# Software-DMA pacing, gather order and on-chip buffer placement in a raw Bass graph-attention and layer-norm kernel

A Trainium2 kernel in raw Bass, reviewed for correctness before it was run.

## The reference

~~~python
import numpy as np
import jax
import jax.numpy as jnp
def _softmax(x, axis=-1):
    return jax.nn.softmax(x, axis=axis)
def _gelu(x):
    return jax.nn.gelu(x, approximate=True)
def _silu(x):
    return jax.nn.silu(x)
def _sigmoid(x):
    return jax.nn.sigmoid(x)
def _layernorm(x, axis=-1, eps=1e-05):
    m = jnp.mean(x, axis=axis, keepdims=True)
    v = jnp.var(x, axis=axis, keepdims=True)
    return (x - m) / jnp.sqrt(v + eps)
def _scatter_add(tgt, idx, src, axis=0):
    return tgt.at[idx].add(src)
def _segment_sum(src, seg, n):
    return jax.ops.segment_sum(src, seg, n)
kernel_name = 'mk_gnn_resnorm_d1_gnn_r64_372df4'
def setup_inputs(seed: int=0):
    np.random.seed(seed)
    _w = jnp.asarray
    def _rec_inputs():
        import jax
        import jax.numpy as jnp
        _gk = jax.random.key(seed)
        x = -0.000202 + 1 * jax.random.normal(jax.random.fold_in(_gk, 1), (100000, 128), jnp.float32)
        src = jax.random.randint(jax.random.fold_in(_gk, 2), (25000,), 0, 100000, jnp.int32)
        dst = jax.random.randint(jax.random.fold_in(_gk, 3), (25000,), 0, 100000, jnp.int32)
        _o = jnp.argsort(dst, stable=True)
        src = src[_o]
        dst = dst[_o]
        edge_attr_3 = 0.00011001 + 1.00018 * jax.random.normal(jax.random.fold_in(_gk, 11), (25000, 3), jnp.float32)
        edge_weight1 = jax.random.uniform(jax.random.fold_in(_gk, 13), (25000, 1), jnp.float32, 0.0, 1)
        node_vec = jax.random.uniform(jax.random.fold_in(_gk, 14), (100000,), jnp.float32, 0.0, 0.999973)
        return (x, src, dst, edge_attr_3, edge_weight1, node_vec)
    x, src, dst, edge_attr_3, edge_weight1, node_vec = _rec_inputs()
    def _L0_gnn_setup():
        import jax, jax.numpy as jnp
        import numpy as np
        N_NODES = 50000
        N_EDGES = 25000
        HIDDEN = 128
        SPATIAL = 3
        SCORE_HIDDEN = 128
        EPS = 1e-12
        key = jax.random.key(seed)
        ks = jax.random.split(key, 12)
        s = 0.02
        return {'h': jax.random.normal(ks[0], (N_NODES, HIDDEN), dtype=jnp.float32), 'edge_index': jax.random.randint(ks[1], (2, N_EDGES), 0, N_NODES, dtype=jnp.int64), 'rel_pos': jax.random.normal(ks[2], (N_EDGES, SPATIAL), dtype=jnp.float32), 'distance': jax.random.uniform(ks[3], (N_EDGES, 1), dtype=jnp.float32), 'node_weight': jax.random.uniform(ks[4], (N_NODES,), dtype=jnp.float32), 'W1': jax.random.normal(ks[5], (2 * HIDDEN + SPATIAL + 1, SCORE_HIDDEN), dtype=jnp.float32) * s, 'b1': jnp.zeros((SCORE_HIDDEN,), dtype=jnp.float32), 'W2': jax.random.normal(ks[6], (SCORE_HIDDEN, SCORE_HIDDEN), dtype=jnp.float32) * s, 'b2': jnp.zeros((SCORE_HIDDEN,), dtype=jnp.float32), 'W3': jax.random.normal(ks[7], (SCORE_HIDDEN, 1), dtype=jnp.float32) * s, 'b3': jnp.zeros((1,), dtype=jnp.float32), 'Wv': jax.random.normal(ks[8], (HIDDEN, HIDDEN), dtype=jnp.float32) * s}
    _L0_gnn_all = _L0_gnn_setup()
    _L0_gnn_in = {k: v for k, v in _L0_gnn_all.items() if k in ('W1', 'b1', 'W2', 'b2', 'W3', 'b3', 'Wv')}
    del _L0_gnn_all
    return {'x': x, 'src': src, 'dst': dst, 'edge_attr_3': edge_attr_3, 'edge_weight1': edge_weight1, 'node_vec': node_vec, 'L0_gnn_W1': _L0_gnn_in['W1'], 'L0_gnn_b1': _L0_gnn_in['b1'], 'L0_gnn_W2': _L0_gnn_in['W2'], 'L0_gnn_b2': _L0_gnn_in['b2'], 'L0_gnn_W3': _L0_gnn_in['W3'], 'L0_gnn_b3': _L0_gnn_in['b3'], 'L0_gnn_Wv': _L0_gnn_in['Wv']}
def reference(x, src, dst, edge_attr_3, edge_weight1, node_vec, L0_gnn_W1, L0_gnn_b1, L0_gnn_W2, L0_gnn_b2, L0_gnn_W3, L0_gnn_b3, L0_gnn_Wv):
    import jax
    import jax.numpy as jnp
    def _L0_gnn_ref(h, edge_index, rel_pos, distance, node_weight, W1, b1, W2, b2, W3, b3, Wv):
        import jax, jax.numpy as jnp
        import numpy as np
        N_NODES = 50000
        N_EDGES = 25000
        HIDDEN = 128
        SPATIAL = 3
        SCORE_HIDDEN = 128
        EPS = 1e-12
        num_nodes = h.shape[0]
        dst, src = (edge_index[0], edge_index[1])
        edge_feat = jnp.concatenate([h[dst], h[src], rel_pos, distance], axis=-1)
        x = jax.nn.silu(edge_feat @ W1 + b1)
        x = jax.nn.silu(x @ W2 + b2)
        scores = (x @ W3 + b3)[:, 0]
        mx = jax.ops.segment_max(scores, dst, num_segments=num_nodes)
        exp_scores = jnp.exp(scores - mx[dst])
        den = jax.ops.segment_sum(exp_scores, dst, num_segments=num_nodes)
        alpha = exp_scores / (den[dst] + EPS)
        msg = h[src] @ Wv * (alpha * node_weight[src])[:, None]
        out = jax.ops.segment_sum(msg, dst, num_segments=num_nodes)
        return h + out
    edge_index = jnp.stack([src, dst])
    x = _layernorm(x + _L0_gnn_ref(x, edge_index, edge_attr_3, edge_weight1, node_vec, L0_gnn_W1, L0_gnn_b1, L0_gnn_W2, L0_gnn_b2, L0_gnn_W3, L0_gnn_b3, L0_gnn_Wv), axis=-1)
    return x
_drawn_inputs = setup_inputs
def setup_inputs(seed=0):
    import zlib
    import numpy as np
    out = dict(_drawn_inputs(seed))
    spreads = {'L0_gnn_b1': (0.0, 2.0), 'L0_gnn_b2': (0.0, 2.0)}
    factors = {'edge_attr_3': 25.245,
     'edge_weight1': 64.0,
     'node_vec': 3.821,
     'L0_gnn_W1': 8.0,
     'L0_gnn_W2': 22.713,
     'L0_gnn_W3': 8.0}
    for name, (base, spread) in spreads.items():
        noise = np.random.default_rng([zlib.crc32(name.encode()), seed]).standard_normal(out[name].shape)
        drawn = base * np.exp(spread * noise) if base else spread * noise
        out[name] = jnp.asarray(drawn.astype(out[name].dtype))
    for name, factor in factors.items():
        out[name] = (out[name] * factor).astype(out[name].dtype)
    return out
~~~

## The kernel before

This version failed with a semaphore race:

~~~text
SemaphoreRace: Pool (I-861) waits for semaphore $159 hs_in1 >= 32, which can be met by Pool (I-849) (incremented it to 16), Pool (I-852) (incremented it to 32) and also by Pool (I-855) (incremented it to 48), Pool (I-858) (incremented it to 64): on hardware the wait may pass after either.
~~~

Parts that the change does not touch are left out, as marked.

~~~python
from contextlib import ExitStack
import concourse.bass as bass
from concourse import mybir
F32 = mybir.dt.float32
BF16 = mybir.dt.bfloat16
I32 = mybir.dt.int32
ALU = mybir.AluOpType
ACT = mybir.ActivationFunctionType
P = 128
N = 100000
E = 25000
H = 128
TPG = 4
GE = TPG * P
G = -(-E // GE)
EP = G * GE
T = G * TPG
XW = H + 1
RW = 2 * H
BR = 16
BN = P * BR
NB = -(-N // BN)
LASTROW = N - BN
HS_RING, EF_RING, REC_RING, R_RING, X_RING = 6, 4, 3, 12, 4
HK_SEMS, SC_SEMS, Y_SEMS, FAR_RING = 16, 8, 4, 4
ACT_ROWS = 13
BATCH = 4
BT = BATCH * TPG
NBATCH = -(-G // BATCH)
Z_LAG, M_LAG = 9, 8
LAST_STEP = 64
SORTW = 256
SROWS = EP // SORTW
PADV = 3.0e38
HALFN, POSB, NEGB = 50000, 37200, 62799
IDBITS = 15
SORT_STEPS = "s" * 91 + "f" + "s" * 6 + "f" + "s" * 8 + "f" + "s" * 7 + "f" + "s" * 8 + "ffsfs"
SORT_FIRST, SORT_EACH = 8, 3
STEPS = 13
EPS_LN = 1e-5
EPS_DEN = 1e-12
FAR = -1.0e38
SKIP = float(1 << 20)
MAGIC = float(0x5F3759DF)
FLAT = (T + BT) * P
assert SROWS * SORTW == EP and T <= SORTW and EP < 1 << IDBITS and SROWS < P
assert (HALFN - POSB) >> 8 > 0 and NEGB < 255 << 8 and N - POSB < 255 << 8 and (NEGB - HALFN + 1) >> 8 > 0
def sort_plan():
    plan, flips, at = [], [], 0
    while at < len(SORT_STEPS):
        n = 0
        while at + n < len(SORT_STEPS) and n < (SORT_FIRST if len(plan) < 2 else SORT_EACH):
            n += 1
            if SORT_STEPS[at + n - 1] == "f":
                flips.append(len(plan))
                break
        plan.append(n)
        at += n
    return plan, flips
SORT_PLAN, FLIP_TURNS = sort_plan()
TABLE_TURN = len(SORT_PLAN)
HK_FROM = TABLE_TURN + 1
LEAD = 8
REST = 20
B0 = G + 1
assert TABLE_TURN + 1 < G and len(FLIP_TURNS) == 7
def dense_plan():
    first = [1 + 3 * j for j in range(16)]
    return first + [B0 + (k * 9) // 8 for k in range(NB - len(first))]
DSTEP = dense_plan()
SC_FROM = DSTEP[-1] - B0 + 5
def pool_plan():
    order = []
    for g in range(G):
        order.append(("hs", g))
        if g >= HK_FROM:
            order.append(("hk", g - HK_FROM))
    hk, r, sc = G - HK_FROM, 0, 0
    while hk < LEAD:
        order.append(("hk", hk))
        hk += 1
    while r < G or sc < G:
        if r < G:
            order.append(("r", r))
            r += 1
        if hk < G:
            order.append(("hk", hk))
            hk += 1
        elif sc < G and r >= min(SC_FROM, G):
            order.append(("sc", sc))
            sc += 1
    return order
def group_tiles(b):
    return min(BT, T - b * BT)
def gnn_kernel(nc, x, xw, snd_nat, rcv_nat, id_nat, signs, iota, ef_flat, w1, b1, w2, b2, w3, b3, wv, eye, out):
    rec_d = nc.dram_tensor("rec_d", (EP, RW), F32).ap()
    ef_d = nc.dram_tensor("ef_d", (36, EP), BF16).ap()
    far_d = nc.dram_tensor("far_d", (1, FLAT + P), BF16).ap()
    cont_d = nc.dram_tensor("cont_d", (1, FLAT + P), BF16).ap()
    fixi_d = nc.dram_tensor("fixi_d", (1, T), F32).ap()
    fara_d = nc.dram_tensor("fara_d", (1, T), F32).ap()
    part_d = nc.dram_tensor("part_d", (4, NBATCH * BT), F32).ap()
    yf_d = nc.dram_tensor("yf_d", (T, H), F32).ap()
    yl_d = nc.dram_tensor("yl_d", (T, H), F32).ap()
    with ExitStack() as ctx:
        def sb(name, shape, dt=F32):
            return ctx.enter_context(nc.sbuf_tensor(name, shape, dt))
        def sem(name):
            return ctx.enter_context(nc.semaphore(name))
        ident = sb("ident", [P, P])
        ident16 = sb("ident16", [P, P], BF16)
        w1a = sb("w1a", [P, H])
        wsv = sb("wsv", [P, RW])
        w2s = sb("w2s", [P, H])
        wz = sb("wz", [P, 2 * BT - 1])
        w36 = sb("w36", [36, H], BF16)
        bcol = sb("bcol", [P, 3])
        snd_t = sb("snd_t", [P, T], I32)
        id_t = sb("id_t", [P, T], I32)
        kg_t = sb("kg_t", [P, T], I32)
        sidx_t = sb("sidx_t", [P, T], I32)
        kcol = sb("kcol", [P, T])
        kcol16 = sb("kcol16", [P, T], BF16)
        fixi = sb("fixi", [P, 2], I32)
        hk = sb("hk", [P, G, TPG, H])
        region = sb("region", [P, R_RING * TPG * RW])
        xin = sb("xin", [P, X_RING, BR, H])
        hkT = sb("hkT", [P, 2, GE])
        x1 = sb("x1", [P, GE])
        x2 = sb("x2", [P, GE])
        m_q = sb("m_q", [P, 2, TPG, P])
        far = sb("far", [BT, FAR_RING, P + 1], BF16)
        cont = sb("cont", [BT, FAR_RING, P], BF16)
        soft = sb("soft", [BT, 6, P])
        acol = sb("acol", [P, 2, BT])
        part4 = sb("part4", [BT, NBATCH, 4])
        dst = sb("dst", [P, BR, 3])
        drs = sb("drs", [P, 2, 2, BR])
        est = sb("est", [P, 2, BT, 3])
        ers = sb("ers", [P, 2, 2, BT])
        cwd = sb("cwd", [P, 3, BR])
        cwe = sb("cwe", [P, 3, BT])
        rr = region[:].rearrange("p (r q w) -> p r q w", r=R_RING, q=TPG)
        at = [0]
        def part(size):
            at[0] += size
            return region[:, at[0] - size:at[0]]
        hs = part(HS_RING * TPG * XW).rearrange("p (r q w) -> p r q w", r=HS_RING, q=TPG)
        hsT = part(2 * GE).rearrange("p (r e) -> p r e", r=2)
        rec = part(REC_RING * TPG * RW).rearrange("p (r q w) -> p r q w", r=REC_RING, q=TPG)
        ef = part(EF_RING * GE // 2).bitcast(BF16).rearrange("p (r e) -> p r e", r=EF_RING)
        sort_a = part(SORTW)
        sort_b = part(SORTW)
        row = {n: part(SORTW) for n in ("key", "id", "next", "neg", "mul", "start", "sidx", "kg", "pos", "seg", "zero")}
        row_i = part(SORTW).bitcast(I32)
        far16 = part(SORTW // 2).bitcast(BF16)
        cont16 = part(SORTW // 2).bitcast(BF16)
        edge = part(32)
        assert at[0] <= R_RING * TPG * RW, at[0]
        hflat = hk[:].rearrange("p g q h -> p (g q h)")
        taken = [0]
        def early(size):
            taken[0] += size
            return hflat[:, taken[0] - size:taken[0]]
        efc = early(4 * T)
        efr = early(4 * T)
        efp = early(6 * T).bitcast(BF16).rearrange("p (n e) -> p n e", n=3)
        wp = early(3 * H // 2).bitcast(BF16).rearrange("p (n h) -> p n h", n=3)
        wc = early(H)
        wr = early(H)
        rcv_t = early(T).bitcast(I32)
        idrel = early(T)
        sgn = early(8)
        lane = early(SORTW)
        key_f = early(T)
        neg_f = early(T)
        sgn_f = early(T)
        m_i = early(T).bitcast(I32)
        id_i = early(T).bitcast(I32)
        xflat = xin[:].rearrange("p r b h -> p (r b h)")
        used = [0]
        def late(size):
            used[0] += size
            return xflat[:, used[0] - size:used[0]]
        fm = late(4 * T).rearrange("p (k t) -> p k t", k=4)
        fara = late(T)
        cm = late(T + 1)
        cd = late(T + 1)
        cy = late(T + 1)
        fe = late(4 * T).rearrange("p (k t) -> p k t", k=4)
        fv = late(T)
        fw = late(T)
        yfix = late(2 * H).rearrange("p (k h) -> p k h", k=2)
        yrow = late(4 * H).rearrange("p (k h) -> p k h", k=4)
        fixf = late(2)
        bank = [ctx.enter_context(nc.psum_tensor(f"bank{n}", [P, GE], F32)) for n in range(8)]
        S = {n: sem(n) for n in (
            "snd_in", "t_in", "w_in", "wz_in", "wp_ready", "w36_in", "efp_ready", "efp_out", "setup", "consts",
            "T_ready", "hsT_ready", "AM_ready", "rec01", "rec23",
            "flip_ready", "flip_done", "tab_ready", "rows_ready", "rows_out", "fix_in",
            "hkT_done", "hkT_ready", "mm1_done", "x1_ready", "mm2_done", "x2_ready", "score_done", "s_taken",
            "d_ready", "p_ready", "alpha_ready", "alphaT_done", "acol_ready", "krow_ready", "m_ready", "z_ready", "y_done",
            "y_stats", "chain_e", "res_ready", "dstats", "chain_d", "norm_a", "norm_d", "dense_written",
            "parts_ready", "parts_out", "fix_ready", "fixT_done", "fexp_ready", "fexp_done", "fixY_ready", "fixY_done",
            "fix_stats", "chain_f", "fix_res", "fix_out")}
        hs_in = [sem(f"hs_in{r}") for r in range(HS_RING)]
        ef_in = [sem(f"ef_in{r}") for r in range(EF_RING)]
        rec_out = [sem(f"rec_out{r}") for r in range(REC_RING)]
        r_in = [sem(f"r_in{r}") for r in range(R_RING)]
        hk_in = [sem(f"hk_in{r}") for r in range(HK_SEMS)]
        far_in = [sem(f"far_in{r}") for r in range(FAR_RING)]
        x_in = [sem(f"x_in{r}") for r in range(X_RING)]
        stored = [sem(f"stored{r}") for r in range(X_RING)]
        y_out = [sem(f"y_out{r}") for r in range(Y_SEMS)]
        scattered = [sem(f"scattered{r}") for r in range(SC_SEMS)]
        block = ctx.enter_context(nc.Block())
        def wait(eng, s, n):
            if n > 0:
                eng.wait_ge(S[s], n)
        def wait_ring(eng, ring, i, per):
            if i >= 0:
                eng.wait_ge(ring[i % len(ring)], (i // len(ring) + 1) * per)
        def pair(j, q):
            return bank[2 + 2 * (j % 2) + q // 2][:].rearrange("p (two w) -> p two w", two=2)
        def blocks(u):
            return [j for j in range(NB) if DSTEP[j] == u]
        def rows_of(j):
            first = min(j * BN, LASTROW)
            return slice(first, first + BN)
        def batch_of(g):
            return g // BATCH
        def batch_end(b):
            return min(b * BATCH + BATCH, G) - 1
        def chain_turn(b):
            return batch_end(b) + Z_LAG + 1
        def res_turn(g):
            return max(chain_turn(batch_of(g)) + 1 + g % BATCH, g + Z_LAG + BATCH + 1)
        @block.sync
        def _(sp):
            sp.dma_start(snd_t[:], snd_nat).then_inc(S["snd_in"], 16)
            for to, frm in ((efc, ef_flat), (rcv_t, rcv_nat), (idrel, id_nat), (sgn, signs),
                            (lane, iota.to_broadcast((P, SORTW))), (wc[0:4], w1[2 * H:, :])):
                sp.dma_start(to, frm).then_inc(S["t_in"], 16)
            for to, frm in ((ident[:], eye), (w1a[:], w1[0:H, :]), (wsv[:, 0:H], w1[H:2 * H, :]), (w2s[:], w2),
                            (wsv[:, H:RW], wv), (bcol[:, 0:1], b1.rearrange("o h -> h o")),
                            (bcol[:, 1:2], b2.rearrange("o h -> h o")), (bcol[:, 2:3], b3.rearrange("o h -> h o"))):
                sp.dma_start(to, frm).then_inc(S["w_in"], 16)
            sp.wait_ge(S["consts"], 1)
            sp.dma_start(wz[:, BT - 1:BT], w3).then_inc(S["wz_in"], 16)
            def load_block(j):
                wait_ring(sp, stored, j - X_RING, 16)
                sp.dma_start(xin[:, j % X_RING], x[rows_of(j), :].rearrange("(p r) h -> p r h", p=P)
                             ).then_inc(x_in[j % X_RING], 16)
            def store_block(j):
                wait(sp, "norm_a", j + 1)
                wait(sp, "norm_d", j + 1)
                if j == NB - 1:
                    wait_ring(sp, stored, j - 1, 16)
                sp.dma_start(out[rows_of(j), :].rearrange("(p r) h -> p r h", p=P), xin[:, j % X_RING]
                             ).then_inc(stored[j % X_RING], 16)
            def dense(u):
                for j in blocks(u - 2):
# ... lines 263 to 265 left out
            def load_ef(g):
                wait(sp, "AM_ready", 2 * (g - EF_RING + 1))
                sp.dma_start(ef[0:36, g % EF_RING, :], ef_d[:, g * GE:(g + 1) * GE]).then_inc(ef_in[g % EF_RING], 16)
            for j in blocks(1):
                load_block(j)
            sp.wait_ge(S["wp_ready"], 1)
            for i in range(3):
                for k in range(3):
                    sp.dma_start(w36[12 * i + 4 * k:12 * i + 4 * k + 4, :], wp[0:4, k, :]).then_inc(S["w36_in"], 16)
            sp.wait_ge(S["efp_ready"], 1)
            for i in range(3):
                for k in range(3):
                    sp.dma_start(ef_d[12 * i + 4 * k:12 * i + 4 * k + 4, :].rearrange("f (q e) -> (f q) e", q=32),
                                 efp[:, i, :]).then_inc(S["efp_out"], 16)
            sp.wait_ge(S["efp_out"], 144)
            for g in range(2):
                load_ef(g)
            def write_rec(j):
                wait(sp, "rec01", j + 1)
                wait(sp, "rec23", j + 1)
                sp.dma_start(rec_d[j * GE:(j + 1) * GE, :].rearrange("(q p) w -> p q w", p=P), rec[:, j % REC_RING]
                             ).then_inc(rec_out[j % REC_RING], 16)
            def sorted_rows():
                sp.wait_ge(S["rows_ready"], 1)
# ... lines 290 to 300 left out
            for i in range(B0):
                if 2 <= i:
                    write_rec(i - 2)
                if i + 2 < G:
                    load_ef(i + 2)
                if i == TABLE_TURN:
                    sorted_rows()
                dense(i)
            write_rec(G - 1)
            sp.wait_ge(S["rows_out"], 64)
            for b in range(2):
                load_far(b)
            def store_y(g):
                wait(sp, "y_done", g + 1)
                wait_ring(sp, y_out, g - Y_SEMS, 32)
                for to, p in ((yf_d, 0), (yl_d, P - 1)):
                    sp.dma_start(to[g * TPG:(g + 1) * TPG, :].rearrange("(o q) h -> o q h", o=1), hk[p:p + 1, g]
                                 ).then_inc(y_out[g % Y_SEMS], 16)
            for s in range(LAST_STEP):
                if 0 <= s - Z_LAG - 1 < G:
                    store_y(s - Z_LAG - 1)
                if s % BATCH == 0 and 2 <= s // BATCH < NBATCH:
                    load_far(s // BATCH)
                dense(B0 + s)
                if B0 + s == DSTEP[-1] + 3:
                    for r in range(X_RING):
                        sp.wait_ge(stored[r], 16 * len(range(r, NB, X_RING)))
                    sp.sem_inc(S["dense_written"], 1)
            sp.dma_start(fara, fara_d.to_broadcast((P, T))).then_inc(S["fix_in"], 16)
            for k, (first, n) in enumerate(((0, P), (P, T - P))):
                sp.dma_start(fixf[0:n, k:k + 1], fixi_d[0:1, first:first + n].rearrange("o t -> t o")).then_inc(S["fix_in"], 16)
            sp.wait_ge(S["parts_ready"], 1)
            for k in range(4):
                sp.dma_start(part_d[k:k + 1, :].rearrange("o (b i) -> i (o b)", i=BT), part4[:, :, k],
                             allow_slow_non_contiguous=True).then_inc(S["parts_out"], 16)
            sp.wait_ge(S["parts_out"], 64)
            for k in range(4):
                sp.dma_start(fm[:, k, :], part_d[k:k + 1, 0:T].to_broadcast((P, T))).then_inc(S["fix_in"], 16)
            for r in range(Y_SEMS):
                sp.wait_ge(y_out[r], 32 * len(range(r, G, Y_SEMS)))
            for k, frm in ((0, yf_d), (2, yl_d)):
                sp.dma_start(yrow[:, k, :], frm[0:P, :]).then_inc(S["fix_in"], 16)
                sp.dma_start(yrow[0:T - P, k + 1, :], frm[P:T, :]).then_inc(S["fix_in"], 16)
        @block.gpsimd
        def _(pool):
            def gather(to, frm, index, done):
                pool.indirect_dma_start(out=to, out_offset=None, in_=frm,
                                        in_offset=bass.IndirectOffsetOnAxis(ap=index, axis=0)).then_inc(done, 16)
            def scatter(frm, index, done):
                pool.indirect_dma_start(out=out, out_offset=bass.IndirectOffsetOnAxis(ap=index, axis=0),
                                        in_=frm, in_offset=None, bounds_check=N - 1, oob_is_err=False).then_inc(done, 16)
            def landed(kind, g, short=0):
                ring = {"hs": hs_in, "hk": hk_in, "r": r_in, "sc": scattered}[kind]
                pool.wait_ge(ring[g % len(ring)], (g // len(ring) + 1) * 16 * TPG - 16 * short)
            pool.wait_ge(S["snd_in"], 16)
            plan = pool_plan()
            for n, (kind, g) in enumerate(plan):
                if n % 2 == 0 and 0 < n < len(plan) - REST:
                    landed(*plan[n - 1], short=2)
                if kind == "hs":
                    wait(pool, "rec23", g - HS_RING + 1)
                    wait(pool, "rec01", g - HS_RING + 1)
                    for q in range(TPG):
                        t = g * TPG + q
                        gather(hs[:, g % HS_RING, q, :], xw, snd_t[:, t:t + 1], hs_in[g % HS_RING])
                elif kind == "hk":
                    if g == 0:
                        pool.wait_ge(S["tab_ready"], 1)
                        pool.wait_ge(S["efp_out"], 144)
                        pool.wait_ge(S["w36_in"], 144)
                    wait_ring(pool, hk_in, g - HK_SEMS, 16 * TPG)
                    for q in range(TPG):
                        t = g * TPG + q
                        gather(hk[:, g, q, :], x, kg_t[:, t:t + 1], hk_in[g % HK_SEMS])
                elif kind == "r":
                    if g == 0:
                        for r in range(REC_RING):
                            pool.wait_ge(rec_out[r], 16 * len(range(r, G, REC_RING)))
                        pool.wait_ge(S["rows_out"], 64)
                    wait(pool, "z_ready", g - R_RING + 1)
                    for q in range(TPG):
                        t = g * TPG + q
                        gather(rr[:, g % R_RING, q, :], rec_d, id_t[:, t:t + 1], r_in[g % R_RING])
                else:
                    if g == 0:
                        pool.wait_ge(S["dense_written"], 1)
                    wait(pool, "res_ready", g + 1)
                    wait_ring(pool, scattered, g - SC_SEMS, 16 * TPG)
                    for q in range(TPG):
                        t = g * TPG + q
                        scatter(hk[:, g, q, :], sidx_t[:, t:t + 1], scattered[g % SC_SEMS])
            pool.wait_ge(S["fix_res"], 1)
            for k in range(2):
                scatter(yfix[:, k, :], fixi[:, k:k + 1], S["fix_out"])
            for r in range(SC_SEMS):
                pool.wait_ge(scattered[r], 16 * TPG * len(range(r, G, SC_SEMS)))
            pool.wait_ge(S["fix_out"], 32)
        @block.scalar
        def _(act):
            def norm(u, lo, hi):
                for j in blocks(u - 1):
                    if lo == 0:
                        wait(act, "chain_d", (j + 1) * STEPS)
                    for n in range(lo, hi):
                        ins = nc.scalar.activation(xin[:, j % X_RING, n, :], xin[:, j % X_RING, n, :], ACT.Identity,
                                                   bias=drs[:, j % 2, 1, n:n + 1], scale=drs[:, j % 2, 0, n:n + 1])
                    if hi == ACT_ROWS:
                        ins.then_inc(S["norm_a"], 1)
            for i in range(B0):
                if i < G:
                    wait(act, "T_ready", i + 1)
                    wait(act, "AM_ready", 2 * (i - 1))
                    nc.scalar.activation(hsT[:, i % 2, :], bank[i % 2][:], ACT.Copy).then_inc(S["hsT_ready"], 1)
                norm(i, 0, 6)
                if i >= 1:
                    j = i - 1
                    wait_ring(act, rec_out, j - REC_RING, 16)
                    wait(act, "AM_ready", 2 * j + 1)
                    nc.scalar.activation(rec[:, j % REC_RING, 0:2, 0:H], pair(j, 0)[:, :, 0:H], ACT.Copy)
                    for q in range(2):
                        ins = nc.scalar.activation(rec[:, j % REC_RING, q, H:RW], pair(j, 0)[:, q, H:RW], ACT.Identity,
                                                   scale=hs[:, j % HS_RING, q, H:H + 1])
                    ins.then_inc(S["rec01"], 1)
                norm(i, 6, ACT_ROWS)
            for s in range(LAST_STEP):
                if s < G:
                    wait(act, "hkT_done", s + 1)
                    wait(act, "mm1_done", s - 1)
                    nc.scalar.activation(hkT[:, s % 2, :], bank[0][:], ACT.Copy).then_inc(S["hkT_ready"], 1)
                norm(B0 + s, 0, 4)
                if 0 <= s - 2 < G:
                    wait(act, "mm2_done", s - 1)
                    wait(act, "score_done", s - 2)
                    nc.scalar.activation(x2[:], bank[2][:], ACT.Silu, bias=bcol[:, 1:2]).then_inc(S["x2_ready"], 1)
                norm(B0 + s, 4, 8)
                if 0 <= s - 1 < G:
                    wait(act, "mm1_done", s)
                    wait(act, "mm2_done", s - 1)
                    nc.scalar.activation(x1[:], bank[1][:], ACT.Silu, bias=bcol[:, 0:1]).then_inc(S["x1_ready"], 1)
                for b in range(NBATCH):
# ... lines 441 to 445 left out
                for g in range(G):
                    if res_turn(g) == s:
# ... lines 448 to 450 left out
                        for q in range(TPG):
                            n = (g % BATCH) * TPG + q
                            ins = nc.scalar.activation(hk[:, g, q, :], hk[:, g, q, :], ACT.Identity,
                                                       scale=ers[:, b % 2, 0, n:n + 1], bias=ers[:, b % 2, 1, n:n + 1])
                        ins.then_inc(S["res_ready"], 1)
# ... lines 456 to 463 left out
        def _(pe):
            pe.wait_ge(S["w_in"], 128)
            pe.wait_ge(S["wz_in"], 16)
            pe.wait_ge(S["consts"], 2)
            pe.wait_ge(S["w36_in"], 144)
            def flip(n):
                pe.wait_ge(S["flip_ready"], n + 1)
# ... lines 471 to 476 left out
                elif n == 5:
                    pe.transpose(bank[7][:, 0:1], row["neg"][0:1, 0:P], ident[0:1, 0:1])
                    ins = pe.transpose(bank[7][:, 1:2], row["neg"][0:1, P:2 * P], ident[0:1, 0:1])
                else:
                    for k, name in enumerate(("id", "kg", "sidx", "seg")):
                        for h in range(2):
# ... lines 483 to 486 left out
            for i in range(B0):
                if i < G:
                    wait_ring(pe, hs_in, i, 16 * TPG)
                    wait(pe, "hsT_ready", i - 1)
                    for q in range(TPG):
                        ins = pe.transpose(bank[i % 2][:, q * P:(q + 1) * P], hs[:, i % HS_RING, q, 0:H], ident[:])
                    ins.then_inc(S["T_ready"], 1)
                if i >= 1:
# ... lines 495 to 499 left out
                    for q in range(TPG):
                        to = bank[2 + 2 * (j % 2) + q // 2][:, (q % 2) * RW:(q % 2) * RW + RW]
                        pe.matmul(to, hsT[:, j % 2, q * P:(q + 1) * P], wsv[:], start=True, stop=False, skip_group_check=True)
                        ins = pe.matmul(to[:, 0:H], ef[0:36, j % EF_RING, q * P:(q + 1) * P], w36[:], start=False, stop=True,
                                        skip_group_check=True)
                        if q % 2:
# ... lines 506 to 512 left out
            for s in range(LAST_STEP):
                if s < G:
                    wait_ring(pe, hk_in, s, 16 * TPG)
                    wait(pe, "hkT_ready", s)
                    for q in range(TPG):
                        ins = pe.transpose(bank[0][:, q * P:(q + 1) * P], hk[:, s, q, :], ident[:])
                    ins.then_inc(S["hkT_done"], 1)
                g = s - Z_LAG
                if 0 <= g < G:
                    wait(pe, "m_ready", g + 1)
                    wait(pe, "y_done", g - 1)
                    for q in range(TPG):
                        ins = pe.matmul(bank[5 + g % 2][:, q * P:(q + 1) * P], m_q[:, g % 2, q, :], rr[:, g % R_RING, q, H:RW],
                                        start=True, stop=True)
                    ins.then_inc(S["z_ready"], 1)
                g = s - 3
                if 0 <= g < G:
# ... lines 530 to 532 left out
                    for q in range(TPG):
                        n = (g % BATCH) * TPG + q
                        ins = pe.matmul(bank[3][0:BT, 0:P], wz[:, BT - 1 - n:2 * BT - 1 - n], x2[:, q * P:(q + 1) * P],
                                        start=(n == 0), stop=(last and q == TPG - 1), skip_group_check=True)
                    ins.then_inc(S["score_done"], 1)
                g = s - 2
# ... lines 539 to 543 left out
                if 0 <= g < G:
                    wait(pe, "hkT_ready", g + 1)
                    wait_ring(pe, r_in, g, 16 * TPG)
                    wait(pe, "x1_ready", g)
                    pe.matmul(bank[1][:], w1a[:], hkT[:, g % 2, :], start=True, stop=False, skip_group_check=True)
                    for q in range(TPG):
                        ins = pe.matmul(bank[1][:, q * P:(q + 1) * P], rr[:, g % R_RING, q, 0:H], ident[:], is_transpose=True,
                                        start=False, stop=(q == TPG - 1), skip_group_check=True)
                    ins.then_inc(S["mm1_done"], 1)
# ... lines 553 to 575 left out
        def _(dve):
            vec = nc.vector
            count = [0]
            def link(ins):
                count[0] += 1
                ins.then_inc(S["setup"], 1)
                dve.wait_ge(S["setup"], count[0])
            vec.memset(wz[:], 0.0).then_inc(S["consts"], 1)
            vec.memset(part4[:], 0.0)
            vec.memset(row["zero"], 0.0)
            vec.memset(cwd[:], 1.0)
            link(vec.memset(cwe[:], 1.0))
            dve.wait_ge(S["t_in"], 96)
            def split(src, rest, to):
                link(vec.tensor_copy(to[:, 0, :], src))
# ... lines 591 to 594 left out
            split(wc[0:4], wr[0:4], wp[0:4])
            dve.sem_inc(S["wp_ready"], 1)
            split(efc, efr, efp)
            dve.sem_inc(S["efp_ready"], 1)
            dve.wait_ge(S["w_in"], 128)
            vec.tensor_copy(ident16[:], ident[:])
            link(vec.tensor_scalar(wsv[:, H:RW], wsv[:, H:RW], 0.5, None, ALU.mult))
            dve.sem_inc(S["consts"], 1)
            def sort():
                vec.tensor_copy(id_i, idrel)
# ... lines 605 to 622 left out
                def turned_stage(frm, to, k, j):
                    (lo, hi), (tlo, thi) = two(frm, j), two(to, j)
                    for w in (0, 1):
                        up, dn = (v.rearrange("p (m d n) j -> p m d n j", d=2, n=k // (2 * j)) for v in (lo, hi))
                        tup, tdn = (v.rearrange("p (m d n) j -> p m d n j", d=2, n=k // (2 * j)) for v in (tlo, thi))
                        vec.tensor_tensor(tup[:, :, w], up[:, :, w], dn[:, :, w], ALU.max if w else ALU.min)
                        ins = vec.tensor_tensor(tdn[:, :, w], up[:, :, w], dn[:, :, w], ALU.min if w else ALU.max)
                    link(ins)
                flips = [0]
# ... lines 632 to 635 left out
                k = 2
                while k <= SORTW:
                    j = k // 2
                    while j:
                        if k < SORTW:
                            turned_stage(frm, to, k, j)
                        else:
                            stage(frm, to, j)
                        frm, to = to, frm
# ... lines 645 to 647 left out
                for m in range(1, 8):
                    link(vec.tensor_scalar(to, frm, sgn[:, m:m + 1], None, ALU.mult))
                    frm, to = to, frm
                    if m <= 5:
# ... lines 652 to 658 left out
                        frm, to = to, frm
                    else:
                        for back in range(2):
                            if frm is not sort_b:
# ... lines 663 to 675 left out
                    j = SORTW // 2
                    while j:
                        stage(frm, to, j)
                        frm, to = to, frm
# ... lines 680 to 774 left out
            def more(n=1):
                while n and running:
                    if next(running[0], "over") == "over":
                        running.pop(0)
                    else:
                        n -= 1
            def dense_stats(u):
                for j in blocks(u):
                    wait_ring(dve, x_in, j, 16)
                    for n in range(0, BR, 2):
                        ins = vec.bn_stats(dst[:, n:n + 2, :].rearrange("p j w -> p (j w)"),
                                           xin[:, j % X_RING, n:n + 2, :].rearrange("p j h -> p h j"))
                        more()
                    ins.then_inc(S["dstats"], 1)
# ... lines 789 to 792 left out
            def dense_norm(u):
                for j in blocks(u - 1):
                    wait(dve, "chain_d", (j + 1) * STEPS)
                    for n in range(ACT_ROWS, BR):
                        ins = vec.tensor_scalar(xin[:, j % X_RING, n, :], xin[:, j % X_RING, n, :],
                                                drs[:, j % 2, 0, n:n + 1], drs[:, j % 2, 1, n:n + 1], ALU.mult, ALU.add)
                        more()
                    ins.then_inc(S["norm_d"], 1)
            network = sort()
            for i in range(B0):
                steps = SORT_PLAN[i] if i < len(SORT_PLAN) else 0
                dense_norm(i)
                dense_stats(i)
# ... lines 806 to 811 left out
                if i >= 1:
                    j = i - 1
                    wait_ring(dve, rec_out, j - REC_RING, 16)
                    wait(dve, "AM_ready", 2 * j + 2)
                    w = hs[:, j % HS_RING, 2:4, H:H + 1].to_broadcast((P, 2, H))
                    vec.tensor_copy(rec[:, j % REC_RING, 2:4, 0:H], pair(j, 2)[:, :, 0:H])
                    ins = vec.tensor_tensor(rec[:, j % REC_RING, 2:4, H:RW], pair(j, 2)[:, :, H:RW], w, ALU.mult)
                    ins.then_inc(S["rec23"], 1)
                more(99)
            def softmax_first(b):
                n, r = group_tiles(b), b % FAR_RING
                sc, mf, d = soft[0:n, 0, :], soft[0:n, 1, :], soft[0:n, 2, :]
                wait(dve, "score_done", batch_end(b) + 1)
                wait(dve, "alphaT_done", b)
                vec.tensor_scalar(sc, bank[3][0:n, 0:P], bcol[0:n, 2:3], None, ALU.add).then_inc(S["s_taken"], 1)
                more()
                wait_ring(dve, far_in, b, 32)
                dve.wait_ge(S["s_taken"], b + 1)
                link(vec.tensor_tensor_scan(mf, far[0:n, r, 0:P], sc, 0.0, ALU.add, ALU.max))
                link(vec.tensor_tensor_scan(soft[0:n, 4, :][:, ::-1], far[0:n, r, 1:P + 1][:, ::-1], mf[:, ::-1], 0.0, ALU.add, ALU.max))
                vec.tensor_tensor(d, sc, soft[0:n, 4, :], ALU.subtract).then_inc(S["d_ready"], 1)
                vec.tensor_copy(part4[0:n, b, 0:2], soft[0:n, 4, 0:P:P - 1])
            def softmax_second(b):
# ... lines 835 to 854 left out
            def rows(g):
                b = batch_of(g)
                wait(dve, "z_ready", g + 1)
                flat = hk[:, g].rearrange("p q h -> p (q h)")
                vec.tensor_tensor(flat, bank[5 + g % 2][:], flat, ALU.add).then_inc(S["y_done"], 1)
                more(2)
                dve.wait_ge(S["y_done"], g + 1)
                for q in range(0, TPG, 2):
                    n = (g % BATCH) * TPG + q
                    ins = vec.bn_stats(est[:, b % 2, n:n + 2, :].rearrange("p j w -> p (j w)"),
                                       hk[:, g, q:q + 2, :].rearrange("p j h -> p h j"))
                    more()
                ins.then_inc(S["y_stats"], 1)
            for s in range(LAST_STEP):
                u = B0 + s
                dense_norm(u)
                for b in range(NBATCH):
                    if chain_turn(b) == s:
                        def gate(b=b):
                            wait(dve, "res_ready", batch_end(b - 2) + 1 if b >= 2 else 0)
                        running.append(chain(("y_stats", batch_end(b) + 1), group_tiles(b), est[:, b % 2], ers[:, b % 2], cwe,
                                             "chain_e", b * STEPS, gate))
# ... lines 877 to 933 left out
def kernel(x, src, dst, edge_attr_3, edge_weight1, node_vec, L0_gnn_W1, L0_gnn_b1, L0_gnn_W2, L0_gnn_b2, L0_gnn_W3,
# ... lines 935 to 973 left out
    for name, a in arrays.items():
        a = np.ascontiguousarray(a)
        feed[f"in_{name}"] = a
        args.append(nc.dram_tensor(f"in_{name}", a.shape, mb.dt.from_np(a.dtype), kind="ExternalInput").ap())
    out = nc.dram_tensor("out_rows", (N, H), mb.dt.float32, kind="ExternalOutput").ap()
# ... lines 979 to 982 left out
~~~

## The change

The Pool queue should keep gathering without stopping for partly completed groups. Pacing on data arrival is replaced by a small `memset` into `idle` and a wait on its own semaphore, and the final waits for the output scatters move to the Sync engine. The sender-row ring `hs` grows to twelve groups and moves into the tail of `hk`, which is free until late, and the record ring grows to four. All `hk` gathers now come after the `hs` gathers, ten of them ahead of the record gathers, and the sort gets one more long turn early on.

~~~diff
--- before.py
+++ after.py
@@ -20,9 +20,9 @@
 BR = 16
 BN = P * BR
 NB = -(-N // BN)
 LASTROW = N - BN
-HS_RING, EF_RING, REC_RING, R_RING, X_RING = 6, 4, 3, 12, 4
+HS_RING, EF_RING, REC_RING, R_RING, X_RING = 12, 4, 4, 12, 4
 HK_SEMS, SC_SEMS, Y_SEMS, FAR_RING = 16, 8, 4, 4
 ACT_ROWS = 13
 BATCH = 4
 BT = BATCH * TPG
@@ -34,9 +34,9 @@
 PADV = 3.0e38
 HALFN, POSB, NEGB = 50000, 37200, 62799
 IDBITS = 15
 SORT_STEPS = "s" * 91 + "f" + "s" * 6 + "f" + "s" * 8 + "f" + "s" * 7 + "f" + "s" * 8 + "ffsfs"
-SORT_FIRST, SORT_EACH = 8, 3
+SORT_FIRST, SORT_LONG, SORT_EACH = 8, 3, 3
 STEPS = 13
 EPS_LN = 1e-5
 EPS_DEN = 1e-12
 FAR = -1.0e38
@@ -48,9 +48,9 @@
 def sort_plan():
     plan, flips, at = [], [], 0
     while at < len(SORT_STEPS):
         n = 0
-        while at + n < len(SORT_STEPS) and n < (SORT_FIRST if len(plan) < 2 else SORT_EACH):
+        while at + n < len(SORT_STEPS) and n < (SORT_FIRST if len(plan) < SORT_LONG else SORT_EACH):
             n += 1
             if SORT_STEPS[at + n - 1] == "f":
                 flips.append(len(plan))
                 break
@@ -58,10 +58,10 @@
         at += n
     return plan, flips
 SORT_PLAN, FLIP_TURNS = sort_plan()
 TABLE_TURN = len(SORT_PLAN)
-HK_FROM = TABLE_TURN + 1
-LEAD = 8
+HK_FROM = G
+LEAD = 10
 REST = 20
 B0 = G + 1
 assert TABLE_TURN + 1 < G and len(FLIP_TURNS) == 7
 def dense_plan():
@@ -139,14 +139,14 @@
         est = sb("est", [P, 2, BT, 3])
         ers = sb("ers", [P, 2, 2, BT])
         cwd = sb("cwd", [P, 3, BR])
         cwe = sb("cwe", [P, 3, BT])
+        idle = sb("idle", [P, 1])
         rr = region[:].rearrange("p (r q w) -> p r q w", r=R_RING, q=TPG)
         at = [0]
         def part(size):
             at[0] += size
             return region[:, at[0] - size:at[0]]
-        hs = part(HS_RING * TPG * XW).rearrange("p (r q w) -> p r q w", r=HS_RING, q=TPG)
         hsT = part(2 * GE).rearrange("p (r e) -> p r e", r=2)
         rec = part(REC_RING * TPG * RW).rearrange("p (r q w) -> p r q w", r=REC_RING, q=TPG)
         ef = part(EF_RING * GE // 2).bitcast(BF16).rearrange("p (r e) -> p r e", r=EF_RING)
         sort_a = part(SORTW)
@@ -157,8 +157,9 @@
         cont16 = part(SORTW // 2).bitcast(BF16)
         edge = part(32)
         assert at[0] <= R_RING * TPG * RW, at[0]
         hflat = hk[:].rearrange("p g q h -> p (g q h)")
+        hs = hflat[:, G * GE - HS_RING * TPG * XW:].rearrange("p (r q w) -> p r q w", r=HS_RING, q=TPG)
         taken = [0]
         def early(size):
             taken[0] += size
             return hflat[:, taken[0] - size:taken[0]]
@@ -194,9 +195,9 @@
         yrow = late(4 * H).rearrange("p (k h) -> p k h", k=4)
         fixf = late(2)
         bank = [ctx.enter_context(nc.psum_tensor(f"bank{n}", [P, GE], F32)) for n in range(8)]
         S = {n: sem(n) for n in (
-            "snd_in", "t_in", "w_in", "wz_in", "wp_ready", "w36_in", "efp_ready", "efp_out", "setup", "consts",
+            "snd_in", "t_in", "idled", "w_in", "wz_in", "wp_ready", "w36_in", "efp_ready", "efp_out", "setup", "consts",
             "T_ready", "hsT_ready", "AM_ready", "rec01", "rec23",
             "flip_ready", "flip_done", "tab_ready", "rows_ready", "rows_out", "fix_in",
             "hkT_done", "hkT_ready", "mm1_done", "x1_ready", "mm2_done", "x2_ready", "score_done", "s_taken",
             "d_ready", "p_ready", "alpha_ready", "alphaT_done", "acol_ready", "krow_ready", "m_ready", "z_ready", "y_done",
@@ -340,24 +341,25 @@
                 sp.wait_ge(y_out[r], 32 * len(range(r, G, Y_SEMS)))
             for k, frm in ((0, yf_d), (2, yl_d)):
                 sp.dma_start(yrow[:, k, :], frm[0:P, :]).then_inc(S["fix_in"], 16)
                 sp.dma_start(yrow[0:T - P, k + 1, :], frm[P:T, :]).then_inc(S["fix_in"], 16)
+            for r in range(SC_SEMS):
+                sp.wait_ge(scattered[r], 16 * TPG * len(range(r, G, SC_SEMS)))
+            sp.wait_ge(S["fix_out"], 32)
         @block.gpsimd
         def _(pool):
             def gather(to, frm, index, done):
                 pool.indirect_dma_start(out=to, out_offset=None, in_=frm,
                                         in_offset=bass.IndirectOffsetOnAxis(ap=index, axis=0)).then_inc(done, 16)
             def scatter(frm, index, done):
                 pool.indirect_dma_start(out=out, out_offset=bass.IndirectOffsetOnAxis(ap=index, axis=0),
                                         in_=frm, in_offset=None, bounds_check=N - 1, oob_is_err=False).then_inc(done, 16)
-            def landed(kind, g, short=0):
-                ring = {"hs": hs_in, "hk": hk_in, "r": r_in, "sc": scattered}[kind]
-                pool.wait_ge(ring[g % len(ring)], (g // len(ring) + 1) * 16 * TPG - 16 * short)
             pool.wait_ge(S["snd_in"], 16)
             plan = pool_plan()
             for n, (kind, g) in enumerate(plan):
                 if n % 2 == 0 and 0 < n < len(plan) - REST:
-                    landed(*plan[n - 1], short=2)
+                    nc.gpsimd.memset(idle[:], 0.0).then_inc(S["idled"], 1)
+                    pool.wait_ge(S["idled"], n // 2)
                 if kind == "hs":
                     wait(pool, "rec23", g - HS_RING + 1)
                     wait(pool, "rec01", g - HS_RING + 1)
                     for q in range(TPG):
@@ -391,11 +393,8 @@
                         scatter(hk[:, g, q, :], sidx_t[:, t:t + 1], scattered[g % SC_SEMS])
             pool.wait_ge(S["fix_res"], 1)
             for k in range(2):
                 scatter(yfix[:, k, :], fixi[:, k:k + 1], S["fix_out"])
-            for r in range(SC_SEMS):
-                pool.wait_ge(scattered[r], 16 * TPG * len(range(r, G, SC_SEMS)))
-            pool.wait_ge(S["fix_out"], 32)
         @block.scalar
         def _(act):
             def norm(u, lo, hi):
                 for j in blocks(u - 1):
~~~

## The check

The check is the build for the chip, then a run in the instruction-level simulator with its race detector on. The run must end, and the outputs must be finite and agree with the reference within bounds. The ways it can end:

A. it passes
B. a data race: two accesses to the same memory (SBUF, PSUM or DRAM) that nothing orders, a PSUM bank conflict among them
C. a semaphore race: a wait that different increments can meet, or an increment or clear that is not ordered with a wait and can change what the wait sees
D. deadlock or hang: instructions wait on each other for ever, whether the build finds the cycle, the simulator stops, or the run times out
E. NaN or inf turns up in an output or on the way
F. wrong values: finite, but they differ from the reference by more than the check allows
G. a read of memory that was never written or still holds another tile's data, or an access out of bounds
H. the build refuses the kernel: no space, an operand or instruction that the hardware rules do not allow, or a check of the builder such as low-precision accumulation
I. the chip stops the program with an error

## The review, before the run

**Pacing semaphore.** The old fault was a wait for 32 of the 64 that four unordered gathers add. `landed` is gone. Now each even `n` from 2 issues `memset(idle[:], 0.0).then_inc(S["idled"], 1)` and waits for `n // 2`. At n=2 the count is 1, at n=4 it is 2. One increment is outstanding at a time, and each write of `idle` is finished before the next. Safe.

**`hs` ring.** Group g reuses the slot of g-12. Pool waits `rec23` and `rec01` >= g-11, which is group g-12 finished. Both counts follow `AM_ready`, hence PE's transposes and its `hs_in` wait for a full 64. Old reads and old landings are ordered, and no later increment can meet an earlier wait. Safe.

**`hs` inside `hk`.** This aliasing is the main new hazard.
- With G=49, `hk` has 25088 floats per partition. `hs` takes 12\*4\*129 = 6192 of them, from 18896, so it overlaps `hk` groups 36 to 48.
- The visible `early` parts sum to 4828 floats, so they do not touch `hs`.
- `HK_FROM = G` issues no `hk` gather among the `hs` ones. The lead is groups 0 to 9, floats 0 to 5119: clear of `hs`, but over `early`.
- The lead waits for `tab_ready`, `efp_out` and `w36_in`, which cover the sort, the `efp` stores and the `wp` copies.
- Group 10 comes after r group 0, which waits for every `rec_out`. Each record store waited for `rec01` and `rec23`, so every `hs` reader is done long before group 36. Safe.

**Region.** Without `hs` the parts are 1024+4096+1024+512+2816+256+128+128+32 = 10016, under 12288. The r gathers over it wait for all `rec_out` and for `rows_out` >= 64. Safe.

**Record ring.** ACT and DVE both use `wait_ring(..., rec_out, j - REC_RING, 16)`, and Pool's totals are computed from `REC_RING`. Stores sharing a semaphore are four apart and ordered through ACT and DVE. Safe.

**Order and deadlock.**
- The plan is hs 0..48, hk 0..9, then r k with hk 10+k.
- r 12 needs `z_ready` 1, which PE reaches at step 9 with hk 9. That gather is already issued.
- In general r 12+k needs PE step 9+k, while hk is issued through 21+k.
- `hk_in` reuse waits for the group sixteen back.
- `SC_FROM` is 41. Scatter 0 waits for `dense_written`, which Sync raises at step 39 and which needs no r past 40. No cycle.

**Sort plan.** Three turns of eight leave 67 steps: 22 turns of three, then `sf`. `TABLE_TURN` goes from 43 to 41, still with seven flips, so the assert holds. Flip turns are recorded from the same plan. At Sync's turn 41, DVE needs ef group 40 and `rec_out` of group 36, both issued earlier. Safe as far as the shown lines go.

**Final waits.** Sync waits for the full totals on `scattered` and for 32 on `fix_out`. All those increments come from Pool, which does not wait on Sync's tail. Safe.

**Space.** SBUF adds up to about 209,000 bytes per partition, against roughly 212,992 after the scratch given on the Trainium skill's SBUF page. Named semaphores go from 123 to 131. With `hs_in1` at $159 that ends near $230. Fits.

**Numerics and uninitialised reads.** No arithmetic changes. Each `hk` group and each `rr` slot is fully gathered before PE reads it.

**Least trust.** Pool no longer observes arrivals between pairs of groups. Up to 19 groups, 76 gathers, may be unproven at the end of the lead, and more later. The `hs` ring, `hk_in` and `z_ready` still bound this. Using the carveout on the Trainium skill's DMA and hang pages, about nine descriptors per engine per gather comes to roughly 900, which appears to fit. The left-out sort and flip code is the other unknown, along with anything later that the earlier failure kept from being checked.

Chances: A 75%, B 7%, C 5%, D 5%, E 1%, F 3%, G 1%, H 2%, I 1%.

Forecast: A

## The result

The version passed the check. It also gave the right result on a Trainium2 chip.

## Why

The recorded failure pins down one point. In the earlier version, at n=2, `landed(*plan[n - 1], short=2)` waited for hs group 1 at 64 - 32 = 32. Four gathers that nothing orders each add 16 to that semaphore, so a 32 does not say which of them, if any, has landed in full. The tool named that wait: `hs_in1 >= 32`, which increments to 16, 32, 48 and 64 could all take part in meeting.

**Pacing.** The wait is now on `idled`, which only Pool's own memset increments, by 1. The plan has 4 × 49 = 196 entries, so even n from 2 to 174 gives 87 memsets. Each is followed by `pool.wait_ge(S["idled"], n // 2)`, and n // 2 equals the number issued so far. No second increment is in flight at any wait. A wait of n // 2 + 1 would have hung at n=2.

**Gather counts.** The remaining waits on gather semaphores in the printed lines ask for a full group. PE waits `wait_ring(pe, hs_in, i, 16 * TPG)`. Group g+12, which uses the same semaphore and slot, is issued only after `rec23` and `rec01` reach g+1, so PE has already passed the wait for g. Both waits are needed. ACT reads the weight column for q 0 and 1, DVE for q 2 and 3, and dropping one would leave that engine's reads of the weight column unordered with the next gathers into the slot.

**`hs` inside `hk`.** Twelve groups take 6192 floats, from 18896 to 25088, which is `hk` groups 36 to 48. Kept in `region`, the parts would total 16208 against 12288, which the assert does not allow.

- The early parts end at 4828, so they do not meet `hs`.
- With `HK_FROM = G` and `LEAD = 10`, only `hk` 0 to 9 are issued before r group 0. They overwrite the early parts after the waits on `tab_ready`, `efp_out` and `w36_in`.
- r group 0 waits for every `rec_out`. Each record store waited for `rec01` and `rec23`, so all readers of `hs` are finished before `hk` 10 is issued, and so before 36.
- A lead above 36 would put group 36 ahead of that wait, over `hs` slots possibly still being read.

**Record ring.** Slots, semaphores, ACT's and DVE's waits and Pool's totals all use `REC_RING` or `len(ring)`, so going from 3 to 4 leaves no stale constant in the printed lines.

**Order of the plan.** r 12 waits for `z_ready` 1, which PE raises at step 9 after transposing `hk` 9. By then `hk` is issued through 21. Scatter 0 follows r 40 and waits for `dense_written`, raised at step 39.

**Tail.** Sync's new waits stand after its `yrow` loads. Those loads, which increment `fix_in`, are therefore already issued when Sync stops for `scattered` and `fix_out`. Placed before the loads, they could have closed a cycle, if `fix_res` depends on them. The lines that would show this are left out.

**Not settled.** The changes were made together, and no run of one alone is shown. Replacing the partial waits explains why the reported fault is gone. Whether the larger rings, the new lead or the third long sort turn was needed for correctness is not run. The sort and flip code is only partly printed, so its safety rests on the pass.

## On a chip

A simulator pass does not by itself show whether the descriptors of the many gathers now unproven in flight fit the Pool queue's carveout in SBUF; the Trainium skill's page on debugging hangs lists too many of them as a cause of hangs. The chip result shows that this version ended with the right values there; it says nothing of speed or of the margin left in that space.

## The review in hindsight

The forecast was right. Two steps decided it. One was the count under "Pacing semaphore", "At n=2 the count is 1, at n=4 it is 2", which closes the old fault. The other was placing `hs` at `hk` groups 36 to 48 and finding r group 0's wait on every `rec_out` ahead of `hk` 10.

Two steps were looser than they look. "All those increments come from Pool, which does not wait on Sync's tail" skips the `fix_in` loads in that same tail, on which `fix_res` may depend. What keeps it safe is that the new waits stand after those loads. The descriptor estimate, "roughly 900, which appears to fit", was never turned into bytes against the carveout. Neither changed the forecast.

## What to carry to other kernels

When several DMAs with no order among them add to one semaphore, wait only for the total of all of them; a part count can be met by any of them, and the race detector refused one here. If the wait is there only for pacing, give it a semaphore with one increment in flight at a time and check that the waited value equals the number issued. Such a wait shows no DMA to be finished, so check also what still bounds the DMAs and descriptors in flight. When a ring moves into the tail of a buffer that is filled later, work out which parts of that buffer it covers and find the wait that every later writer passes after the last reader.
